# Three-band layout for the CIN weight products, descending field order for the F matrices, four field groups, chunk order swapped in the product turns, four-bank weight transposes

A Trainium2 kernel in raw Bass, reviewed for correctness before it was run.

## The reference

~~~python
import numpy as np
import jax
import jax.numpy as jnp
def _softmax(x, axis=-1):
    return jax.nn.softmax(x, axis=axis)
def _gelu(x):
    return jax.nn.gelu(x, approximate=True)
def _silu(x):
    return jax.nn.silu(x)
def _sigmoid(x):
    return jax.nn.sigmoid(x)
def _layernorm(x, axis=-1, eps=1e-05):
    m = jnp.mean(x, axis=axis, keepdims=True)
    v = jnp.var(x, axis=axis, keepdims=True)
    return (x - m) / jnp.sqrt(v + eps)
def _scatter_add(tgt, idx, src, axis=0):
    return tgt.at[idx].add(src)
def _segment_sum(src, seg, n):
    return jax.ops.segment_sum(src, seg, n)
kernel_name = 'mk_dlrm_tower_d1_rec_r8_7ae8a9'
def setup_inputs(seed: int=0):
    np.random.seed(seed)
    _w = jnp.asarray
    def _rec_inputs():
        import jax
        import jax.numpy as jnp
        _tk = jax.random.key(seed)
        dense_ctx = jax.random.normal(jax.random.fold_in(_tk, 190), (512, 16), jnp.float32)
        ids = jnp.stack([jax.random.randint(jax.random.fold_in(_tk, 200 + f), (512,), 0, v, jnp.int32) for f, v in enumerate([1250, 1000, 1000, 12500, 12500, 125000, 12500, 125000, 1250, 1000, 1000, 1000, 125000, 125000, 12500, 1250, 1000, 125000, 1000, 1000, 1000, 125000, 12500, 125000, 12500, 12500])], axis=1)
        tbl_0 = 0.05 * jax.random.normal(jax.random.fold_in(_tk, 500 + 0), (1250, 32), jnp.float32)
        tbl_1 = 0.05 * jax.random.normal(jax.random.fold_in(_tk, 500 + 1), (1000, 32), jnp.float32)
        tbl_2 = 0.05 * jax.random.normal(jax.random.fold_in(_tk, 500 + 2), (1000, 32), jnp.float32)
        tbl_3 = 0.05 * jax.random.normal(jax.random.fold_in(_tk, 500 + 3), (12500, 32), jnp.float32)
        tbl_4 = 0.05 * jax.random.normal(jax.random.fold_in(_tk, 500 + 4), (12500, 32), jnp.float32)
        tbl_5 = 0.05 * jax.random.normal(jax.random.fold_in(_tk, 500 + 5), (125000, 32), jnp.float32)
        tbl_6 = 0.05 * jax.random.normal(jax.random.fold_in(_tk, 500 + 6), (12500, 32), jnp.float32)
        tbl_7 = 0.05 * jax.random.normal(jax.random.fold_in(_tk, 500 + 7), (125000, 32), jnp.float32)
        tbl_8 = 0.05 * jax.random.normal(jax.random.fold_in(_tk, 500 + 8), (1250, 32), jnp.float32)
        tbl_9 = 0.05 * jax.random.normal(jax.random.fold_in(_tk, 500 + 9), (1000, 32), jnp.float32)
        tbl_10 = 0.05 * jax.random.normal(jax.random.fold_in(_tk, 500 + 10), (1000, 32), jnp.float32)
        tbl_11 = 0.05 * jax.random.normal(jax.random.fold_in(_tk, 500 + 11), (1000, 32), jnp.float32)
        tbl_12 = 0.05 * jax.random.normal(jax.random.fold_in(_tk, 500 + 12), (125000, 32), jnp.float32)
        tbl_13 = 0.05 * jax.random.normal(jax.random.fold_in(_tk, 500 + 13), (125000, 32), jnp.float32)
        tbl_14 = 0.05 * jax.random.normal(jax.random.fold_in(_tk, 500 + 14), (12500, 32), jnp.float32)
        tbl_15 = 0.05 * jax.random.normal(jax.random.fold_in(_tk, 500 + 15), (1250, 32), jnp.float32)
        tbl_16 = 0.05 * jax.random.normal(jax.random.fold_in(_tk, 500 + 16), (1000, 32), jnp.float32)
        tbl_17 = 0.05 * jax.random.normal(jax.random.fold_in(_tk, 500 + 17), (125000, 32), jnp.float32)
        tbl_18 = 0.05 * jax.random.normal(jax.random.fold_in(_tk, 500 + 18), (1000, 32), jnp.float32)
        tbl_19 = 0.05 * jax.random.normal(jax.random.fold_in(_tk, 500 + 19), (1000, 32), jnp.float32)
        tbl_20 = 0.05 * jax.random.normal(jax.random.fold_in(_tk, 500 + 20), (1000, 32), jnp.float32)
        tbl_21 = 0.05 * jax.random.normal(jax.random.fold_in(_tk, 500 + 21), (125000, 32), jnp.float32)
        tbl_22 = 0.05 * jax.random.normal(jax.random.fold_in(_tk, 500 + 22), (12500, 32), jnp.float32)
        tbl_23 = 0.05 * jax.random.normal(jax.random.fold_in(_tk, 500 + 23), (125000, 32), jnp.float32)
        tbl_24 = 0.05 * jax.random.normal(jax.random.fold_in(_tk, 500 + 24), (12500, 32), jnp.float32)
        tbl_25 = 0.05 * jax.random.normal(jax.random.fold_in(_tk, 500 + 25), (12500, 32), jnp.float32)
        _rk = jax.random.fold_in(_tk, 7)
        W_top1 = 0.0606339 * jax.random.normal(jax.random.fold_in(_tk, 801), (272, 512), jnp.float32)
        W_top2 = 0.0441942 * jax.random.normal(jax.random.fold_in(_tk, 802), (512, 256), jnp.float32)
        W_top3 = 0.0625 * jax.random.normal(jax.random.fold_in(_tk, 803), (256, 1), jnp.float32)
        b_top1 = jnp.zeros((512,), jnp.float32)
        b_top2 = jnp.zeros((256,), jnp.float32)
        return (dense_ctx, ids, tbl_0, tbl_1, tbl_2, tbl_3, tbl_4, tbl_5, tbl_6, tbl_7, tbl_8, tbl_9, tbl_10, tbl_11, tbl_12, tbl_13, tbl_14, tbl_15, tbl_16, tbl_17, tbl_18, tbl_19, tbl_20, tbl_21, tbl_22, tbl_23, tbl_24, tbl_25, W_top1, b_top1, W_top2, b_top2, W_top3)
    dense_ctx, ids, tbl_0, tbl_1, tbl_2, tbl_3, tbl_4, tbl_5, tbl_6, tbl_7, tbl_8, tbl_9, tbl_10, tbl_11, tbl_12, tbl_13, tbl_14, tbl_15, tbl_16, tbl_17, tbl_18, tbl_19, tbl_20, tbl_21, tbl_22, tbl_23, tbl_24, tbl_25, W_top1, b_top1, W_top2, b_top2, W_top3 = _rec_inputs()
    def _L0_rec_setup():
        import jax, jax.numpy as jnp
        import numpy as np
        M_FIELDS = 26
        H1 = 128
        H2 = 128
        BATCH = 256
        EMB_K = 32
        def _cin_layer(x_prev, x0, W, b):
            return jnp.einsum('bik,bjk,hij->bhk', x_prev, x0, W) + b[None, :, None]
        key = jax.random.key(seed)
        k0, k1, k2, k3, k4 = jax.random.split(key, 5)
        inputs = jax.random.normal(k0, (BATCH, M_FIELDS, EMB_K), dtype=jnp.float32)
        W1 = jax.random.normal(k1, (H1, M_FIELDS, M_FIELDS), dtype=jnp.float32) * 0.05
        b1 = jax.random.normal(k2, (H1,), dtype=jnp.float32) * 0.05
        W2 = jax.random.normal(k3, (H2, H1, M_FIELDS), dtype=jnp.float32) * 0.05
        b2 = jax.random.normal(k4, (H2,), dtype=jnp.float32) * 0.05
        return {'inputs': inputs, 'W1': W1, 'b1': b1, 'W2': W2, 'b2': b2}
    _L0_rec_all = _L0_rec_setup()
    _L0_rec_in = {k: v for k, v in _L0_rec_all.items() if k in ('W1', 'b1', 'W2', 'b2')}
    del _L0_rec_all
    return {'dense_ctx': dense_ctx, 'ids': ids, 'tbl_0': tbl_0, 'tbl_1': tbl_1, 'tbl_2': tbl_2, 'tbl_3': tbl_3, 'tbl_4': tbl_4, 'tbl_5': tbl_5, 'tbl_6': tbl_6, 'tbl_7': tbl_7, 'tbl_8': tbl_8, 'tbl_9': tbl_9, 'tbl_10': tbl_10, 'tbl_11': tbl_11, 'tbl_12': tbl_12, 'tbl_13': tbl_13, 'tbl_14': tbl_14, 'tbl_15': tbl_15, 'tbl_16': tbl_16, 'tbl_17': tbl_17, 'tbl_18': tbl_18, 'tbl_19': tbl_19, 'tbl_20': tbl_20, 'tbl_21': tbl_21, 'tbl_22': tbl_22, 'tbl_23': tbl_23, 'tbl_24': tbl_24, 'tbl_25': tbl_25, 'W_top1': W_top1, 'b_top1': b_top1, 'W_top2': W_top2, 'b_top2': b_top2, 'W_top3': W_top3, 'L0_rec_W1': _L0_rec_in['W1'], 'L0_rec_b1': _L0_rec_in['b1'], 'L0_rec_W2': _L0_rec_in['W2'], 'L0_rec_b2': _L0_rec_in['b2']}
def reference(dense_ctx, ids, tbl_0, tbl_1, tbl_2, tbl_3, tbl_4, tbl_5, tbl_6, tbl_7, tbl_8, tbl_9, tbl_10, tbl_11, tbl_12, tbl_13, tbl_14, tbl_15, tbl_16, tbl_17, tbl_18, tbl_19, tbl_20, tbl_21, tbl_22, tbl_23, tbl_24, tbl_25, W_top1, b_top1, W_top2, b_top2, W_top3, L0_rec_W1, L0_rec_b1, L0_rec_W2, L0_rec_b2):
    import jax
    import jax.numpy as jnp
    def _L0_rec_ref(inputs, W1, b1, W2, b2):
        import jax, jax.numpy as jnp
        import numpy as np
        M_FIELDS = 26
        H1 = 128
        H2 = 128
        BATCH = 256
        EMB_K = 32
        def _cin_layer(x_prev, x0, W, b):
            return jnp.einsum('bik,bjk,hij->bhk', x_prev, x0, W) + b[None, :, None]
        x1 = _cin_layer(inputs, inputs, W1, b1)
        x2 = _cin_layer(x1, inputs, W2, b2)
        res = jnp.concatenate([x1, x2], axis=1)
        return jnp.sum(res, axis=-1)
    e = jnp.stack([tbl_0[ids[:, 0]], tbl_1[ids[:, 1]], tbl_2[ids[:, 2]], tbl_3[ids[:, 3]], tbl_4[ids[:, 4]], tbl_5[ids[:, 5]], tbl_6[ids[:, 6]], tbl_7[ids[:, 7]], tbl_8[ids[:, 8]], tbl_9[ids[:, 9]], tbl_10[ids[:, 10]], tbl_11[ids[:, 11]], tbl_12[ids[:, 12]], tbl_13[ids[:, 13]], tbl_14[ids[:, 14]], tbl_15[ids[:, 15]], tbl_16[ids[:, 16]], tbl_17[ids[:, 17]], tbl_18[ids[:, 18]], tbl_19[ids[:, 19]], tbl_20[ids[:, 20]], tbl_21[ids[:, 21]], tbl_22[ids[:, 22]], tbl_23[ids[:, 23]], tbl_24[ids[:, 24]], tbl_25[ids[:, 25]]], axis=1)
    z = _L0_rec_ref(e, L0_rec_W1, L0_rec_b1, L0_rec_W2, L0_rec_b2)
    z = z.reshape(z.shape[0], -1)
    h = jnp.concatenate([z, dense_ctx], axis=1)
    h = jnp.maximum(h @ W_top1 + b_top1, 0.0)
    h = jnp.maximum(h @ W_top2 + b_top2, 0.0)
    y = h @ W_top3
    return y
_drawn_inputs = setup_inputs
def setup_inputs(seed=0):
    import zlib
    import numpy as np
    out = dict(_drawn_inputs(seed))
    spreads = {'b_top1': (0.0, 2.0), 'b_top2': (0.0, 0.8)}
    factors = {'tbl_0': 8.0,
     'tbl_1': 8.0,
     'tbl_2': 8.0,
     'tbl_3': 8.0,
     'tbl_4': 8.0,
     'tbl_5': 8.0,
     'tbl_6': 8.0,
     'tbl_7': 8.0,
     'tbl_8': 8.0,
     'tbl_9': 8.0,
     'tbl_10': 8.0,
     'tbl_11': 8.0,
     'tbl_12': 8.0,
     'tbl_13': 8.0,
     'tbl_14': 8.0,
     'tbl_15': 8.0,
     'tbl_16': 8.0,
     'tbl_17': 8.0,
     'tbl_18': 8.0,
     'tbl_19': 8.0,
     'tbl_20': 8.0,
     'tbl_21': 7.701,
     'tbl_22': 8.0,
     'tbl_23': 8.0,
     'tbl_24': 8.0,
     'tbl_25': 8.0,
     'L0_rec_W1': 8.0,
     'L0_rec_W2': 4.119,
     'dense_ctx': 5.77}
    for name, (base, spread) in spreads.items():
        noise = np.random.default_rng([zlib.crc32(name.encode()), seed]).standard_normal(out[name].shape)
        drawn = base * np.exp(spread * noise) if base else spread * noise
        out[name] = jnp.asarray(drawn.astype(out[name].dtype))
    for name, factor in factors.items():
        out[name] = (out[name] * factor).astype(out[name].dtype)
    return out
~~~

## The kernel before

This version passed the check below.

~~~python
import concourse.bass as bass
from concourse import mybir
from contextlib import ExitStack
P = 128
BATCH, FIELDS, EMB, HID = 512, 26, 32, 128
DENSE, TOP1, TOP2 = 16, 512, 256
TILES = BATCH // P
QUADS = P // EMB
STEPS = P // QUADS
def tri(m):
    return m * (m + 1) // 2
XF, CUT = 18, 13
ONE = FIELDS
Y_ROW = tri(CUT)
ROWS = (Y_ROW + tri(FIELDS - XF), tri(XF) - tri(CUT) + FIELDS)
LIN = tri(XF) - tri(CUT)
PAIRS = sum(ROWS)
SINGLES = (FIELDS + 1, FIELDS + 1 - CUT)
SLOTS = sum(SINGLES)
W_LIN = FIELDS + FIELDS - CUT
W_ONE = W_LIN + 1
W_MIX = W_ONE + 2
WSLOTS = W_MIX + FIELDS - XF
LO = 13
BAND0 = LO * LO
BANDS = BAND0 + (FIELDS - LO) * FIELDS
FW = BANDS + 1
GROUPS = [(0, 13), (13, 18), (18, 26)]
NG = len(GROUPS)
BANK_STEPS = (4, 8)
TURNS = STEPS // BANK_STEPS[1]
def t_slot(chunk, single):
    return single if chunk == 0 else SINGLES[0] + single - CUT
def w_slot(chunk, single):
    return single if chunk == 0 else FIELDS + single - CUT
def pair_row(m):
    if m >= XF:
        return 0, Y_ROW + tri(m - XF)
    return (0, tri(m)) if m < CUT else (1, tri(m) - tri(CUT))
def band_row(m):
    return m * LO if m < LO else BAND0 + (m - LO) * FIELDS
def program(nc, ids, tables, dense, W1, b1, W2, b2, Wt1, bt1, Wt2, bt2, Wt3, y):
    f32, i32 = mybir.dt.float32, mybir.dt.int32
    ALU, ACT = mybir.AluOpType, mybir.ActivationFunctionType
    ctx = ExitStack()
    with ctx:
        def sb(name, shape, dt=f32):
            return ctx.enter_context(nc.sbuf_tensor(name, shape, dt))
        def ps(name):
            return ctx.enter_context(nc.psum_tensor(name, [P, 512], f32))
        def sem(name):
            return ctx.enter_context(nc.semaphore(name))
        idx = sb("idx", [P, TILES, FIELDS], i32)
        rows = sb("rows", [P, TILES, FIELDS * EMB])
        eT = sb("eT", [P, STEPS, FIELDS])
        e_diag = sb("e_diag", [P, STEPS, FIELDS + 1, QUADS])
        region1 = sb("region1", [P, max(FIELDS * FW, WSLOTS * P + STEPS * PAIRS)])
        F = region1[:, 0:FIELDS * FW].rearrange("p (j n) -> p j n", n=FW)
        WT = region1[:, 0:WSLOTS * P].rearrange("p (s h) -> p s h", h=P)
        pairs = [sb("pairs", [P, STEPS, PAIRS])[:, :, :],
                 region1[:, WSLOTS * P:WSLOTS * P + STEPS * PAIRS].rearrange("p (s r) -> p s r", r=PAIRS)]
        region2 = sb("region2", [P, WSLOTS * P])
        w2 = region2[:, 0:HID * FIELDS].rearrange("p (i j) -> p i j", j=FIELDS)
        wsym = region2[:, :].rearrange("p (s r) -> p s r", r=P)
        region3 = sb("region3", [P, SLOTS * P])
        w2T = region3[:, 0:FIELDS * P].rearrange("p (j h) -> p j h", h=P)
        T = region3[:, :].rearrange("p (s n) -> p s n", n=P)
        w1 = sb("w1", [P, FIELDS, FIELDS])
        S = sb("S", [P, FW])
        ident = sb("ident", [P, P])
        wt1 = sb("wt1", [P, 2, TOP1])
        wt1d = sb("wt1d", [DENSE, TOP1])
        wt2 = sb("wt2", [P, TOP1 // P, TOP2])
        wt3 = sb("wt3", [P, TOP2 // P])
        bias = sb("bias", [P, 8])
        bias_k = sb("bias_k", [P, 2])
        dense_rows = sb("dense_rows", [P, TILES, DENSE])
        denseT = sb("denseT", [DENSE, TILES, STEPS, QUADS])
        z = sb("z", [P, 2, P])
        h1 = sb("h1", [P, TOP1 // P, P])
        h2 = sb("h2", [P, TOP2 // P, P])
        yrow = sb("yrow", [1, TILES, QUADS, STEPS])
        p_t = [[ps("p_t00"), ps("p_t01")], [ps("p_t10"), ps("p_t11")]]
        p_z2, p_h1, p_x, p_w = ps("p_z2"), ps("p_h1"), ps("p_x"), ps("p_w")
        p_w2 = [p_t[0][0], p_t[0][1], p_w, p_x]
        p_f = [p_t[1][0], p_t[1][1], p_z2, p_h1]
        p_wt = [p_w, p_x]
        ids_in, w1_in, w2_in, b1_in, small_in, dense_in, top_in = map(
            sem, ("ids_in", "w1_in", "w2_in", "b1_in", "small_in", "dense_in", "top_in"))
        field_in = [[sem(f"field_in{t}_{g}") for g in range(NG)] for t in range(TILES)]
        ident_zero, ident_ready = sem("ident_zero"), sem("ident_ready")
        diag_zero, static_ready = sem("diag_zero"), sem("static_ready")
        dense_t, dense_saved = sem("dense_t"), sem("dense_saved")
        w2t_done, w2t_saved = sem("w2t_done"), sem("w2t_saved")
        s_sum, s_ready = sem("s_sum"), sem("s_ready")
        f_done, f_saved = sem("f_done"), sem("f_saved")
        wsym_zero, wsym_part, wsym_base, wsym_ready = map(
            sem, ("wsym_zero", "wsym_part", "wsym_base", "wsym_ready"))
        wt_done = sem("wt_done")
        wt_saved = [sem("wt_saved_act"), sem("wt_saved_dve")]
        et_ready, pairs_ready, diag_ready = map(sem, ("et_ready", "pairs_ready", "diag_ready"))
        t_done = [sem("t0_done"), sem("t1_done")]
        t_saved = [sem("t0_saved"), sem("t1_saved")]
        z1_done, z2_done, z_saved = map(sem, ("z1_done", "z2_done", "z_saved"))
        h1_done, h1_saved, h2_done, h2_saved, y_done, y_saved = map(
            sem, ("h1_done", "h1_saved", "h2_done", "h2_saved", "y_done", "y_saved"))
        h1_saved_dve, h2_saved_dve = sem("h1_saved_dve"), sem("h2_saved_dve")
        bias_ready, out_done = sem("bias_ready"), sem("out_done")
        W2T_BANKS = -(-FIELDS // 4)
        WT_BANKS = -(-WSLOTS // 4)
        SMALL = 4
        LAST = TILES - 1
        BANKS = [STEPS // n for n in BANK_STEPS]
        def h1_sum(c):
            bank = (p_h1, p_w)[c // 2]
            return bank[:, c % 2 * P:(c % 2 + 1) * P]
        def h2_sum(c):
            return p_x[:, P:2 * P] if c == 0 else p_w[:, 3 * P:4 * P]
        block = ctx.enter_context(nc.Block())
        @block.sync
        def _(sp):
            sp.dma_start(idx[:, :, :], ids.rearrange("(t p) f -> p t f", p=P)).then_inc(ids_in, 16)
            sp.dma_start(region2[:, 0:HID * FIELDS], W2.rearrange("h i j -> h (i j)")).then_inc(w2_in, 16)
            sp.dma_start(wt1[:, :, :], Wt1[0:2 * P, :].rearrange("(c p) n -> p c n", p=P)).then_inc(top_in, 16)
            sp.dma_start(wt1d[:, :], Wt1[2 * P:2 * P + DENSE, :]).then_inc(top_in, 16)
            sp.dma_start(wt2[:, :, :], Wt2.rearrange("(c p) n -> p c n", p=P)).then_inc(top_in, 16)
            sp.dma_start(wt3[:, :], Wt3.rearrange("(c p) o -> p (c o)", p=P),
                         allow_slow_non_contiguous=True).then_inc(top_in, 16)
            sp.wait_ge(y_saved, TILES)
            sp.dma_start(y.rearrange("b o -> o b"), yrow[:, :, :, :].rearrange("o t q s -> o (t q s)")
                         ).then_inc(out_done, 16)
            sp.wait_ge(out_done, 16)
        @block.gpsimd
        def _(pool):
            nc.gpsimd.memset(ident[:, :], 0.0).then_inc(ident_zero, 1)
            pool.wait_ge(ident_zero, 1)
            nc.gpsimd.affine_select(out=ident[:, :], in_=ident[:, :], compare_op=ALU.not_equal, fill=1.0,
                                    base=0, pattern=[[-1, P]], channel_multiplier=1).then_inc(ident_ready, 1)
            pool.wait_ge(ids_in, 16)
            for t in range(TILES):
                for g, (f0, f1) in enumerate(GROUPS):
                    for f in range(f0, f1):
                        pool.indirect_dma_start(
                            rows[:, t, f * EMB:(f + 1) * EMB], None, tables[f],
                            bass.IndirectOffsetOnAxis(ap=idx[:, t, f:f + 1], axis=0),
                        ).then_inc(field_in[t][g], 16)
        @block.scalar
        def _(act):
            act.dma_start(S[:, BANDS:FW], b1.unsqueeze(1), allow_slow_non_contiguous=True).then_inc(b1_in, 16)
            act.dma_start(w1[:, :, :], W1).then_inc(w1_in, 16)
            act.dma_start(bias[:, 0:1], b1.unsqueeze(1), allow_slow_non_contiguous=True).then_inc(small_in, 16)
            act.dma_start(bias[:, 1:2], b2.unsqueeze(1), allow_slow_non_contiguous=True).then_inc(small_in, 16)
            act.dma_start(bias[:, 2:6], bt1.rearrange("(c p) -> p c", p=P),
                          allow_slow_non_contiguous=True).then_inc(small_in, 16)
            act.dma_start(bias[:, 6:8], bt2.rearrange("(c p) -> p c", p=P),
                          allow_slow_non_contiguous=True).then_inc(small_in, 16)
            act.dma_start(dense_rows[:, :, :], dense.rearrange("(t p) d -> p t d", p=P)).then_inc(dense_in, 16)
            def save_bank(t, chunk, i):
                n = BANKS[chunk] * t + i
                steps, ns = BANK_STEPS[chunk], SINGLES[chunk]
                col, s0 = i * steps * QUADS, t_slot(chunk, 0 if chunk == 0 else CUT)
                act.wait_ge(t_done[chunk], n + 1)
                nc.scalar.copy(
                    T[0:ROWS[chunk], s0:s0 + ns, col:col + steps * QUADS].rearrange("p s (b q) -> p s b q", q=QUADS),
                    p_t[chunk][i % 2][0:ROWS[chunk], 0:steps * ns * QUADS].rearrange(
                        "p (b s q) -> p s b q", b=steps, q=QUADS),
                ).then_inc(t_saved[chunk], 1)
            def save_turn(t, k):
                save_bank(t, 0, 2 * k)
                save_bank(t, 0, 2 * k + 1)
                save_bank(t, 1, k)
            def save_z(t):
                act.wait_ge(bias_ready, 1)
                if t:
                    act.wait_ge(h1_done, t)
                act.wait_ge(z1_done, t + 1)
                nc.scalar.activation(z[:, 0, :], p_x[:, 0:P], ACT.Identity, bias=bias_k[:, 0:1]).then_inc(z_saved, 1)
                act.wait_ge(z2_done, t + 1)
                nc.scalar.activation(z[:, 1, :], p_z2[:, 0:P], ACT.Identity, bias=bias_k[:, 1:2]).then_inc(z_saved, 1)
            def save_h1(t):
                act.wait_ge(h1_done, t + 1)
                if t:
                    act.wait_ge(h2_done, t)
                for c in range(TOP1 // P // (2 if t == LAST else 1)):
                    last = nc.scalar.activation(h1[:, c, :], h1_sum(c), ACT.Relu, bias=bias[:, 2 + c:3 + c])
                last.then_inc(h1_saved, 1)
            def save_h2(t):
                act.wait_ge(h2_done, t + 1)
                if t:
                    act.wait_ge(y_done, t)
                for c in range(TOP2 // P // (2 if t == LAST else 1)):
                    last = nc.scalar.activation(h2[:, c, :], h2_sum(c), ACT.Relu, bias=bias[:, 6 + c:7 + c])
                last.then_inc(h2_saved, 1)
            def save_y(t):
                act.wait_ge(y_done, t + 1)
                nc.scalar.copy(yrow[0:1, t, :, :],
                               p_x[0:1, 3 * P:4 * P].rearrange("o (s q) -> o q s", q=QUADS)).then_inc(y_saved, 1)
            def save_w2t(i):
                n = min(4, FIELDS - 4 * i)
                act.wait_ge(w2t_done, i + 1)
                nc.scalar.copy(w2T[:, 4 * i:4 * i + n, :],
                               p_w2[i % 4][:, 0:n * P].rearrange("p (j h) -> p j h", h=P)).then_inc(w2t_saved, 1)
            for i in range(W2T_BANKS):
                save_w2t(i)
            def base_weight(m):
                (chunk, r), a0 = pair_row(m), XF if m >= XF else 0
                return nc.scalar.copy(wsym[:, w_slot(chunk, m), r:r + m + 1 - a0],
                                      F[:, m, band_row(m) + a0:band_row(m) + m + 1])
            def z1_weight(m):
                (chunk, r), a0 = pair_row(m), XF if m >= XF else 0
                return nc.scalar.copy(wsym[:, W_ONE + chunk, r:r + m + 1 - a0],
                                      S[:, band_row(m) + a0:band_row(m) + m + 1])
            START = 12
            weights_left = list(range(FIELDS))
            for j in range(FIELDS):
                act.wait_ge(f_done, j + 1)
                nc.scalar.copy(F[:, j, :], p_f[j % 4][:, 0:FW]).then_inc(f_saved, 1)
                if j == START:
                    act.wait_ge(wsym_zero, 1)
                if j >= START:
                    act.wait_ge(f_saved, j)
                    for m in [m for m in weights_left if m < j][:3]:
                        weights_left.remove(m)
                        base_weight(m)
                        z1_weight(m)
            act.wait_ge(f_saved, FIELDS)
            for m in weights_left:
                base_weight(m)
                z1_weight(m)
            nc.scalar.copy(wsym[:, W_LIN, LIN:LIN + FIELDS], F[:, :, BANDS])
            nc.scalar.copy(wsym[:, W_MIX:WSLOTS, LIN:LIN + XF],
                           S[:, band_row(XF):BANDS].rearrange("p (m l) -> p m l", l=FIELDS)[:, :, 0:XF]
                           ).then_inc(wsym_base, 1)
            act.wait_ge(dense_t, 1)
            nc.scalar.copy(denseT[:, :, :, :],
                           p_x[0:DENSE, :].rearrange("d (t q s) -> d t s q", t=TILES, q=QUADS)).then_inc(dense_saved, 1)
            for k in range(TURNS):
                save_turn(0, k)
            act.wait_ge(wsym_ready, 1)
            for i in range(0, WT_BANKS, 2):
                n = min(4, WSLOTS - 4 * i)
                act.wait_ge(wt_done, i + 1)
                nc.scalar.copy(WT[0:ROWS[0], 4 * i:4 * i + n, :],
                               p_wt[0][0:ROWS[0], 0:n * P].rearrange("p (s h) -> p s h", h=P)).then_inc(wt_saved[0], 1)
            for t in range(1, TILES):
                save_z(t - 1)
                save_turn(t, 0)
                save_h1(t - 1)
                save_turn(t, 1)
                save_h2(t - 1)
                save_turn(t, 2)
                save_y(t - 1)
                save_turn(t, 3)
            save_z(TILES - 1)
            save_h1(TILES - 1)
            save_h2(TILES - 1)
            save_y(TILES - 1)
        @block.vector
        def _(dve):
            dve.wait_ge(w1_in, 16)
            nc.vector.tensor_tensor(
                S[:, 0:BAND0].rearrange("p (m l) -> p m l", l=LO), w1[:, 0:LO, 0:LO],
                w1[:, 0:LO, 0:LO].rearrange("p l m -> p m l"), ALU.add)
            nc.vector.tensor_tensor(
                S[:, BAND0:BANDS].rearrange("p (m l) -> p m l", l=FIELDS), w1[:, LO:FIELDS, :],
                w1[:, :, LO:FIELDS].rearrange("p l m -> p m l"), ALU.add).then_inc(s_sum, 1)
            dve.wait_ge(s_sum, 1)
            w1f = w1[:, :, :].rearrange("p l m -> p (l m)")
            nc.vector.tensor_copy(S[:, 0:BAND0:LO + 1], w1f[:, 0:LO * FIELDS:FIELDS + 1])
            nc.vector.tensor_copy(S[:, BAND0 + LO:BANDS:FIELDS + 1],
                                  w1f[:, LO * (FIELDS + 1)::FIELDS + 1]).then_inc(s_ready, 1)
            nc.vector.memset(e_diag[:, :, :, :], 0.0).then_inc(diag_zero, 1)
            dve.wait_ge(diag_zero, 1)
            for q in range(QUADS):
                last = nc.vector.memset(e_diag[q * EMB:(q + 1) * EMB, :, ONE, q], 1.0)
            last.then_inc(static_ready, 1)
            dve.wait_ge(small_in, 16 * SMALL)
            nc.vector.tensor_scalar(bias_k[:, :], bias[:, 0:2], float(EMB), None, ALU.mult).then_inc(bias_ready, 1)
            def group(t, g):
                f0, f1 = GROUPS[g]
                dve.wait_ge(field_in[t][g], 16 * (f1 - f0))
                if t and g == 0:
                    dve.wait_ge(diag_ready, t)
                nc.vector.transpose(eT[:, :, f0:f1].rearrange("p b f -> p f b"),
                                    rows[:, t, f0 * EMB:f1 * EMB].rearrange("p (f k) -> p f k", k=EMB)
                                    ).then_inc(et_ready, 1)
                dve.wait_ge(et_ready, NG * t + g + 1)
                if t == 1 and g == 0:
                    dve.wait_ge(wsym_ready, 1)
                if t >= 2 and g == 0:
                    dve.wait_ge(t_done[1], BANKS[1] * (t - 1))
                for m in range(f0, f1):
                    (chunk, r), a0 = pair_row(m), XF if m >= XF else 0
                    r += chunk * ROWS[0]
                    last = nc.vector.tensor_tensor(
                        pairs[t % 2][:, :, r:r + m + 1 - a0], eT[:, :, a0:m + 1],
                        eT[:, :, m:m + 1].to_broadcast([P, STEPS, m + 1 - a0]), ALU.mult)
                last.then_inc(pairs_ready, 1)
            def singles(t):
                if t:
                    dve.wait_ge(t_done[1], BANKS[1] * t)
                nc.vector.tensor_copy(pairs[t % 2][:, :, ROWS[0] + LIN:PAIRS], eT[:, :, :])
                for q in range(QUADS):
                    part = slice(q * EMB, (q + 1) * EMB)
                    last = nc.vector.tensor_copy(e_diag[part, :, 0:FIELDS, q], eT[part, :, :])
                last.then_inc(diag_ready, 1)
            def block_rows(block_, m0, m1):
                if m1 <= LO:
                    return block_[:, m0 * LO:m1 * LO].rearrange("p (m l) -> p m l", l=LO)
                return block_[:, band_row(m0):band_row(m0) + (m1 - m0) * FIELDS].rearrange("p (m l) -> p m l", l=FIELDS)
            def column(m0, m1, a0, a1, b):
                w = LO if m1 <= LO else FIELDS
                part = F[:, a0:a1, band_row(m0):band_row(m0) + (m1 - m0) * w]
                return part.rearrange("p a (m l) -> p m a l", l=w)[:, :, :, b]
            def bands(c0):
                return [(a, b) for a, b in ((c0, LO), (max(c0, LO), FIELDS)) if a < b]
            def weights(b):
                (chunk, r), a0 = pair_row(b), XF if b >= XF else 0
                return a0, lambda c0, c1, a1: wsym[:, w_slot(chunk, c0):w_slot(chunk, c1 - 1) + 1, r:r + a1 - a0]
            def symmetrize():
                dve.wait_ge(wsym_zero, 1)
                dve.wait_ge(f_saved, FIELDS)
                for b in range(FIELDS - 1):
                    a0, dst = weights(b)
                    src = band_row(b)
                    for c0, c1 in bands(b + 1):
                        nc.vector.tensor_tensor(dst(c0, c1, b + 1), F[:, c0:c1, src + a0:src + b + 1],
                                                block_rows(F[:, b, :], c0, c1)[:, :, a0:b + 1], ALU.add)
                for c in range(XF, FIELDS):
                    r = pair_row(c)[1]
                    src = band_row(c)
                    last = nc.vector.tensor_tensor(
                        wsym[:, 0:XF, r:r + c + 1 - XF], F[:, 0:XF, src + XF:src + c + 1],
                        F[:, XF:c + 1, src:src + XF].rearrange("p b a -> p a b"), ALU.add)
                last.then_inc(wsym_part, 1)
                dve.wait_ge(wsym_part, 1)
                dve.wait_ge(wsym_base, 1)
                for b in range(1, FIELDS):
                    a0, dst = weights(b)
                    if b > a0:
                        for c0, c1 in bands(b):
                            nc.vector.tensor_tensor(dst(c0, c1, b), dst(c0, c1, b), column(c0, c1, a0, b, b), ALU.add)
                for c in range(XF + 1, FIELDS):
                    r = pair_row(c)[1]
                    dst = wsym[:, 0:XF, r:r + c - XF]
                    last = nc.vector.tensor_tensor(
                        dst, dst, block_rows(F[:, c, :], XF, c)[:, :, 0:XF].rearrange("p b a -> p a b"), ALU.add)
                last.then_inc(wsym_ready, 1)
            dve.wait_ge(w2t_done, W2T_BANKS)
            nc.vector.memset(region2[:, :], 0.0).then_inc(wsym_zero, 1)
            for g in range(NG):
                group(0, g)
            singles(0)
            symmetrize()
            for i in range(1, WT_BANKS, 2):
                n = min(4, WSLOTS - 4 * i)
                dve.wait_ge(wt_done, i + 1)
                nc.vector.tensor_copy(WT[0:ROWS[0], 4 * i:4 * i + n, :],
                                      p_wt[1][0:ROWS[0], 0:n * P].rearrange("p (s h) -> p s h", h=P)
                                      ).then_inc(wt_saved[1], 1)
            for t in range(1, TILES):
                for g in range(NG):
                    group(t, g)
                singles(t)
            dve.wait_ge(h1_done, TILES)
            dve.wait_ge(h2_done, LAST)
            for c in (2, 3):
                last = nc.vector.tensor_scalar(h1[:, c, :], h1_sum(c), bias[:, 2 + c:3 + c], 0.0, ALU.add, ALU.max)
            last.then_inc(h1_saved_dve, 1)
            dve.wait_ge(h2_done, TILES)
            dve.wait_ge(y_done, LAST)
            nc.vector.tensor_scalar(h2[:, 1, :], h2_sum(1), bias[:, 7:8], 0.0, ALU.add, ALU.max).then_inc(h2_saved_dve, 1)
        @block.tensor
        def _(pe):
            pe.wait_ge(ident_ready, 1)
            pe.wait_ge(w2_in, 16)
            for i in range(W2T_BANKS):
                if i >= 4:
                    pe.wait_ge(w2t_saved, i - 3)
                for j in range(4 * i, min(4 * i + 4, FIELDS)):
                    last = nc.tensor.transpose(p_w2[i % 4][:, (j % 4) * P:(j % 4 + 1) * P], w2[:, :, j], ident[:, :])
                last.then_inc(w2t_done, 1)
            pe.wait_ge(s_ready, 1)
            pe.wait_ge(b1_in, 16)
            for j in range(FIELDS):
                if j % 4 == 0:
                    pe.wait_ge(w2t_saved, j // 4 + 1)
                if j >= 4:
                    pe.wait_ge(f_saved, j - 3)
                nc.tensor.matmul(p_f[j % 4][:, 0:FW], w2T[:, j, :], S[:, :], start=True, stop=True).then_inc(f_done, 1)
            pe.wait_ge(dense_in, 16)
            for t in range(TILES):
                last = nc.tensor.matmul(p_x[0:DENSE, t * P:(t + 1) * P], dense_rows[:, t, :], ident[:, :],
                                        start=True, stop=True)
            last.then_inc(dense_t, 1)
            def products(t, chunk, i):
                n = BANKS[chunk] * t + i
                if n >= 2:
                    pe.wait_ge(t_saved[chunk], n - 1)
                w, steps = SINGLES[chunk] * QUADS, BANK_STEPS[chunk]
                r0, s0 = chunk * ROWS[0], chunk * CUT
                for b in range(steps):
                    s = i * steps + b
                    last = nc.tensor.matmul(
                        p_t[chunk][i % 2][0:ROWS[chunk], b * w:(b + 1) * w], pairs[t % 2][:, s, r0:r0 + ROWS[chunk]],
                        e_diag[:, s, s0:FIELDS + 1, :].rearrange("p j q -> p (j q)"), start=True, stop=True)
                last.then_inc(t_done[chunk], 1)
            def turn(t, k):
                if k == 0:
                    pe.wait_ge(pairs_ready, NG * (t + 1))
                    pe.wait_ge(diag_ready, t + 1)
                    if t == 0:
                        pe.wait_ge(f_saved, FIELDS)
                products(t, 0, 2 * k)
                products(t, 0, 2 * k + 1)
                products(t, 1, k)
            def weighted(out, terms):
                for n, (w, s, chunk) in enumerate(terms):
                    last = nc.tensor.matmul(out, WT[0:ROWS[chunk], w, :], T[0:ROWS[chunk], s, :],
                                            start=(n == 0), stop=(n == len(terms) - 1))
                return last
            def z_sums(t):
                for chunk in (0, 1):
                    pe.wait_ge(t_saved[chunk], BANKS[chunk] * (t + 1))
                if t:
                    pe.wait_ge(y_saved, t)
                    pe.wait_ge(z_saved, 2 * t)
                weighted(p_x[:, 0:P],
                         [(W_ONE, t_slot(0, ONE), 0), (W_ONE + 1, t_slot(1, ONE), 1)]
                         + [(W_MIX + c - XF, t_slot(1, c), 1) for c in range(XF, FIELDS)]).then_inc(z1_done, 1)
                weighted(p_z2[:, 0:P],
                         [(w_slot(0, c), t_slot(0, c), 0) for c in range(FIELDS)]
                         + [(w_slot(1, c), t_slot(1, c), 1) for c in range(CUT, FIELDS)]
                         + [(W_LIN, t_slot(1, ONE), 1)]).then_inc(z2_done, 1)
            def h1_sums(t):
                if t == 0:
                    pe.wait_ge(top_in, 16 * 4)
                    pe.wait_ge(dense_saved, 1)
                if t:
                    pe.wait_ge(h1_saved, t)
                    pe.wait_ge(h2_saved, t)
                terms = [(wt1d[:, :], denseT[:, t, :, :].rearrange("d s q -> d (s q)")),
                         (wt1[:, 0, :], z[:, 0, :]), (wt1[:, 1, :], z[:, 1, :])]
                for n, (w, x) in enumerate(terms):
                    if n:
                        pe.wait_ge(z_saved, 2 * t + n)
                    for c in range(TOP1 // P):
                        last = nc.tensor.matmul(h1_sum(c), w[:, c * P:(c + 1) * P], x,
                                                start=(n == 0 and c % 2 == 0), stop=(n == 2), skip_group_check=True)
                last.then_inc(h1_done, 1)
            def h2_sums(t):
                pe.wait_ge(h1_saved, t + 1)
                if t == LAST:
                    pe.wait_ge(h1_saved_dve, 1)
                for c in range(TOP2 // P):
                    for k in range(TOP1 // P):
                        last = nc.tensor.matmul(h2_sum(c), wt2[:, k, c * P:(c + 1) * P], h1[:, k, :],
                                                start=(k == 0), stop=(k == TOP1 // P - 1))
                last.then_inc(h2_done, 1)
            def y_sums(t):
                pe.wait_ge(h2_saved, t + 1)
                if t == LAST:
                    pe.wait_ge(h2_saved_dve, 1)
                for k in range(TOP2 // P):
                    last = nc.tensor.matmul(p_x[0:1, 3 * P:4 * P], wt3[:, k:k + 1], h2[:, k, :],
                                            start=(k == 0), stop=(k == TOP2 // P - 1))
                last.then_inc(y_done, 1)
            for k in range(TURNS):
                turn(0, k)
            pe.wait_ge(wsym_ready, 1)
            pe.wait_ge(wsym_base, 1)
            pe.wait_ge(dense_saved, 1)
            for i in range(WT_BANKS):
                if i >= 2:
                    pe.wait_ge(wt_saved[i % 2], i // 2)
                for s in range(4 * i, min(4 * i + 4, WSLOTS)):
                    last = nc.tensor.transpose(p_wt[i % 2][0:ROWS[0], (s % 4) * P:(s % 4 + 1) * P],
                                               wsym[:, s, 0:ROWS[0]], ident[:, :])
                last.then_inc(wt_done, 1)
            pe.wait_ge(wt_saved[0], -(-WT_BANKS // 2))
            pe.wait_ge(wt_saved[1], WT_BANKS // 2)
            z_sums(0)
            for t in range(1, TILES):
                turn(t, 0)
                h1_sums(t - 1)
                turn(t, 1)
                h2_sums(t - 1)
                turn(t, 2)
                y_sums(t - 1)
                turn(t, 3)
                z_sums(t)
            h1_sums(TILES - 1)
            h2_sums(TILES - 1)
            y_sums(TILES - 1)
def kernel(**inputs):
    import numpy as np
    import concourse.bacc as bacc
    from concourse.bass_utils import run_bass_kernel_spmd
    nc = bacc.Bacc("TRN2", target_bir_lowering=False, num_devices=1)
    arrays = {}
    def dram(name):
        a = np.ascontiguousarray(inputs[name])
        arrays[f"in_{name}"] = a
        return nc.dram_tensor(f"in_{name}", a.shape, mybir.dt.from_np(a.dtype), kind="ExternalInput").ap()
    y = nc.dram_tensor("out_y", (BATCH, 1), mybir.dt.float32, kind="ExternalOutput").ap()
    program(nc, dram("ids"), [dram(f"tbl_{f}") for f in range(FIELDS)], dram("dense_ctx"),
            dram("L0_rec_W1"), dram("L0_rec_b1"), dram("L0_rec_W2"), dram("L0_rec_b2"),
            dram("W_top1"), dram("b_top1"), dram("W_top2"), dram("b_top2"), dram("W_top3"), y)
    result = run_bass_kernel_spmd(nc, [arrays], core_ids=[0])
    return result.results[0]["out_y"]
~~~

## The change

The change shrinks the symmetrised first-layer matrix from two bands to three, so each F product has 452 columns instead of 508. It builds F from the last field downwards, so that DVE can form the sums for fields 9 to 25 while ScalarE is still evacuating the rest. The last fields become a small fourth gather group, and the single-field copies are split to match. Chunk 1 runs before chunk 0 in each turn so that the z1 sum can start early, and the weight transposes rotate over four PSUM banks, with one tile-1 pair group moved ahead of the DVE evacuations.

~~~diff
--- before.py
+++ after.py
@@ -20,13 +20,15 @@
 W_LIN = FIELDS + FIELDS - CUT
 W_ONE = W_LIN + 1
 W_MIX = W_ONE + 2
 WSLOTS = W_MIX + FIELDS - XF
-LO = 13
-BAND0 = LO * LO
-BANDS = BAND0 + (FIELDS - LO) * FIELDS
+BAND = [(0, 9), (9, 18), (18, 26)]
+BAND_AT = [0]
+for m0_, m1_ in BAND:
+    BAND_AT.append(BAND_AT[-1] + (m1_ - m0_) * m1_)
+BANDS = BAND_AT[-1]
 FW = BANDS + 1
-GROUPS = [(0, 13), (13, 18), (18, 26)]
+GROUPS = [(0, 13), (13, 18), (18, 24), (24, 26)]
 NG = len(GROUPS)
 BANK_STEPS = (4, 8)
 TURNS = STEPS // BANK_STEPS[1]
 def t_slot(chunk, single):
@@ -36,10 +38,13 @@
 def pair_row(m):
     if m >= XF:
         return 0, Y_ROW + tri(m - XF)
     return (0, tri(m)) if m < CUT else (1, tri(m) - tri(CUT))
+def band_of(m):
+    return next(n for n, (m0, m1) in enumerate(BAND) if m0 <= m < m1)
 def band_row(m):
-    return m * LO if m < LO else BAND0 + (m - LO) * FIELDS
+    n = band_of(m)
+    return BAND_AT[n] + (m - BAND[n][0]) * BAND[n][1]
 def program(nc, ids, tables, dense, W1, b1, W2, b2, Wt1, bt1, Wt2, bt2, Wt3, y):
     f32, i32 = mybir.dt.float32, mybir.dt.int32
     ALU, ACT = mybir.AluOpType, mybir.ActivationFunctionType
     ctx = ExitStack()
@@ -62,9 +67,9 @@
         region2 = sb("region2", [P, WSLOTS * P])
         w2 = region2[:, 0:HID * FIELDS].rearrange("p (i j) -> p i j", j=FIELDS)
         wsym = region2[:, :].rearrange("p (s r) -> p s r", r=P)
         region3 = sb("region3", [P, SLOTS * P])
-        w2T = region3[:, 0:FIELDS * P].rearrange("p (j h) -> p j h", h=P)
+        w2T = region3[:, 0:FIELDS * P].rearrange("p (n h) -> p n h", h=P)
         T = region3[:, :].rearrange("p (s n) -> p s n", n=P)
         w1 = sb("w1", [P, FIELDS, FIELDS])
         S = sb("S", [P, FW])
         ident = sb("ident", [P, P])
@@ -83,9 +88,9 @@
         p_t = [[ps("p_t00"), ps("p_t01")], [ps("p_t10"), ps("p_t11")]]
         p_z2, p_h1, p_x, p_w = ps("p_z2"), ps("p_h1"), ps("p_x"), ps("p_w")
         p_w2 = [p_t[0][0], p_t[0][1], p_w, p_x]
         p_f = [p_t[1][0], p_t[1][1], p_z2, p_h1]
-        p_wt = [p_w, p_x]
+        p_wt = [p_w, p_x, p_z2, p_h1]
         ids_in, w1_in, w2_in, b1_in, small_in, dense_in, top_in = map(
             sem, ("ids_in", "w1_in", "w2_in", "b1_in", "small_in", "dense_in", "top_in"))
         field_in = [[sem(f"field_in{t}_{g}") for g in range(NG)] for t in range(TILES)]
         ident_zero, ident_ready = sem("ident_zero"), sem("ident_ready")
@@ -96,9 +101,9 @@
         f_done, f_saved = sem("f_done"), sem("f_saved")
         wsym_zero, wsym_part, wsym_base, wsym_ready = map(
             sem, ("wsym_zero", "wsym_part", "wsym_base", "wsym_ready"))
         wt_done = sem("wt_done")
-        wt_saved = [sem("wt_saved_act"), sem("wt_saved_dve")]
+        wt_saved = [sem(f"wt_saved{n}") for n in range(4)]
         et_ready, pairs_ready, diag_ready = map(sem, ("et_ready", "pairs_ready", "diag_ready"))
         t_done = [sem("t0_done"), sem("t1_done")]
         t_saved = [sem("t0_saved"), sem("t1_saved")]
         z1_done, z2_done, z_saved = map(sem, ("z1_done", "z2_done", "z_saved"))
@@ -108,8 +113,9 @@
         bias_ready, out_done = sem("bias_ready"), sem("out_done")
         W2T_BANKS = -(-FIELDS // 4)
         WT_BANKS = -(-WSLOTS // 4)
         SMALL = 4
+        SUM_EARLY = 9
         LAST = TILES - 1
         BANKS = [STEPS // n for n in BANK_STEPS]
         def h1_sum(c):
             bank = (p_h1, p_w)[c // 2]
@@ -165,11 +171,11 @@
                     p_t[chunk][i % 2][0:ROWS[chunk], 0:steps * ns * QUADS].rearrange(
                         "p (b s q) -> p s b q", b=steps, q=QUADS),
                 ).then_inc(t_saved[chunk], 1)
             def save_turn(t, k):
+                save_bank(t, 1, k)
                 save_bank(t, 0, 2 * k)
                 save_bank(t, 0, 2 * k + 1)
-                save_bank(t, 1, k)
             def save_z(t):
                 act.wait_ge(bias_ready, 1)
                 if t:
                     act.wait_ge(h1_done, t)
@@ -210,22 +216,23 @@
                 (chunk, r), a0 = pair_row(m), XF if m >= XF else 0
                 return nc.scalar.copy(wsym[:, W_ONE + chunk, r:r + m + 1 - a0],
                                       S[:, band_row(m) + a0:band_row(m) + m + 1])
             START = 12
-            weights_left = list(range(FIELDS))
-            for j in range(FIELDS):
-                act.wait_ge(f_done, j + 1)
-                nc.scalar.copy(F[:, j, :], p_f[j % 4][:, 0:FW]).then_inc(f_saved, 1)
-                if j == START:
+            copied = 0
+            for n in range(FIELDS):
+                j = FIELDS - 1 - n
+                act.wait_ge(f_done, n + 1)
+                nc.scalar.copy(F[:, j, :], p_f[n % 4][:, 0:FW]).then_inc(f_saved, 1)
+                if n == START:
                     act.wait_ge(wsym_zero, 1)
-                if j >= START:
-                    act.wait_ge(f_saved, j)
-                    for m in [m for m in weights_left if m < j][:3]:
-                        weights_left.remove(m)
-                        base_weight(m)
-                        z1_weight(m)
+                if n >= START:
+                    act.wait_ge(f_saved, n)
+                    for _ in range(min(2, n - copied)):
+                        base_weight(FIELDS - 1 - copied)
+                        z1_weight(FIELDS - 1 - copied)
+                        copied += 1
             act.wait_ge(f_saved, FIELDS)
-            for m in weights_left:
+            for m in range(FIELDS - 1 - copied, -1, -1):
                 base_weight(m)
                 z1_weight(m)
             nc.scalar.copy(wsym[:, W_LIN, LIN:LIN + FIELDS], F[:, :, BANDS])
             nc.scalar.copy(wsym[:, W_MIX:WSLOTS, LIN:LIN + XF],
@@ -236,13 +243,13 @@
                            p_x[0:DENSE, :].rearrange("d (t q s) -> d t s q", t=TILES, q=QUADS)).then_inc(dense_saved, 1)
             for k in range(TURNS):
                 save_turn(0, k)
             act.wait_ge(wsym_ready, 1)
-            for i in range(0, WT_BANKS, 2):
+            for i in [i for i in range(WT_BANKS) if i % 4 < 3]:
                 n = min(4, WSLOTS - 4 * i)
                 act.wait_ge(wt_done, i + 1)
                 nc.scalar.copy(WT[0:ROWS[0], 4 * i:4 * i + n, :],
-                               p_wt[0][0:ROWS[0], 0:n * P].rearrange("p (s h) -> p s h", h=P)).then_inc(wt_saved[0], 1)
+                               p_wt[i % 4][0:ROWS[0], 0:n * P].rearrange("p (s h) -> p s h", h=P)).then_inc(wt_saved[i % 4], 1)
             for t in range(1, TILES):
                 save_z(t - 1)
                 save_turn(t, 0)
                 save_h1(t - 1)
@@ -257,19 +264,19 @@
             save_y(TILES - 1)
         @block.vector
         def _(dve):
             dve.wait_ge(w1_in, 16)
-            nc.vector.tensor_tensor(
-                S[:, 0:BAND0].rearrange("p (m l) -> p m l", l=LO), w1[:, 0:LO, 0:LO],
-                w1[:, 0:LO, 0:LO].rearrange("p l m -> p m l"), ALU.add)
-            nc.vector.tensor_tensor(
-                S[:, BAND0:BANDS].rearrange("p (m l) -> p m l", l=FIELDS), w1[:, LO:FIELDS, :],
-                w1[:, :, LO:FIELDS].rearrange("p l m -> p m l"), ALU.add).then_inc(s_sum, 1)
+            for n, (m0, m1) in enumerate(BAND):
+                last = nc.vector.tensor_tensor(
+                    S[:, BAND_AT[n]:BAND_AT[n + 1]].rearrange("p (m l) -> p m l", l=m1), w1[:, m0:m1, 0:m1],
+                    w1[:, 0:m1, m0:m1].rearrange("p l m -> p m l"), ALU.add)
+            last.then_inc(s_sum, 1)
             dve.wait_ge(s_sum, 1)
             w1f = w1[:, :, :].rearrange("p l m -> p (l m)")
-            nc.vector.tensor_copy(S[:, 0:BAND0:LO + 1], w1f[:, 0:LO * FIELDS:FIELDS + 1])
-            nc.vector.tensor_copy(S[:, BAND0 + LO:BANDS:FIELDS + 1],
-                                  w1f[:, LO * (FIELDS + 1)::FIELDS + 1]).then_inc(s_ready, 1)
+            for n, (m0, m1) in enumerate(BAND):
+                last = nc.vector.tensor_copy(S[:, BAND_AT[n] + m0:BAND_AT[n + 1]:m1 + 1],
+                                             w1f[:, m0 * (FIELDS + 1):(m1 - 1) * (FIELDS + 1) + 1:FIELDS + 1])
+            last.then_inc(s_ready, 1)
             nc.vector.memset(e_diag[:, :, :, :], 0.0).then_inc(diag_zero, 1)
             dve.wait_ge(diag_zero, 1)
             for q in range(QUADS):
                 last = nc.vector.memset(e_diag[q * EMB:(q + 1) * EMB, :, ONE, q], 1.0)
@@ -287,46 +294,48 @@
                 dve.wait_ge(et_ready, NG * t + g + 1)
                 if t == 1 and g == 0:
                     dve.wait_ge(wsym_ready, 1)
                 if t >= 2 and g == 0:
-                    dve.wait_ge(t_done[1], BANKS[1] * (t - 1))
+                    dve.wait_ge(t_done[0], BANKS[0] * (t - 1))
                 for m in range(f0, f1):
                     (chunk, r), a0 = pair_row(m), XF if m >= XF else 0
                     r += chunk * ROWS[0]
                     last = nc.vector.tensor_tensor(
                         pairs[t % 2][:, :, r:r + m + 1 - a0], eT[:, :, a0:m + 1],
                         eT[:, :, m:m + 1].to_broadcast([P, STEPS, m + 1 - a0]), ALU.mult)
                 last.then_inc(pairs_ready, 1)
-            def singles(t):
-                if t:
-                    dve.wait_ge(t_done[1], BANKS[1] * t)
-                nc.vector.tensor_copy(pairs[t % 2][:, :, ROWS[0] + LIN:PAIRS], eT[:, :, :])
+            def singles(t, f0, f1):
+                if t and f0 == 0:
+                    dve.wait_ge(t_done[0], BANKS[0] * t)
+                r = ROWS[0] + LIN
+                nc.vector.tensor_copy(pairs[t % 2][:, :, r + f0:r + f1], eT[:, :, f0:f1])
                 for q in range(QUADS):
                     part = slice(q * EMB, (q + 1) * EMB)
-                    last = nc.vector.tensor_copy(e_diag[part, :, 0:FIELDS, q], eT[part, :, :])
-                last.then_inc(diag_ready, 1)
+                    last = nc.vector.tensor_copy(e_diag[part, :, f0:f1, q], eT[part, :, f0:f1])
+                if f1 == FIELDS:
+                    last.then_inc(diag_ready, 1)
             def block_rows(block_, m0, m1):
-                if m1 <= LO:
-                    return block_[:, m0 * LO:m1 * LO].rearrange("p (m l) -> p m l", l=LO)
-                return block_[:, band_row(m0):band_row(m0) + (m1 - m0) * FIELDS].rearrange("p (m l) -> p m l", l=FIELDS)
+                w = BAND[band_of(m0)][1]
+                return block_[:, band_row(m0):band_row(m0) + (m1 - m0) * w].rearrange("p (m l) -> p m l", l=w)
             def column(m0, m1, a0, a1, b):
-                w = LO if m1 <= LO else FIELDS
+                w = BAND[band_of(m0)][1]
                 part = F[:, a0:a1, band_row(m0):band_row(m0) + (m1 - m0) * w]
                 return part.rearrange("p a (m l) -> p m a l", l=w)[:, :, :, b]
             def bands(c0):
-                return [(a, b) for a, b in ((c0, LO), (max(c0, LO), FIELDS)) if a < b]
+                return [(max(c0, m0), m1) for m0, m1 in BAND if c0 < m1]
             def weights(b):
                 (chunk, r), a0 = pair_row(b), XF if b >= XF else 0
                 return a0, lambda c0, c1, a1: wsym[:, w_slot(chunk, c0):w_slot(chunk, c1 - 1) + 1, r:r + a1 - a0]
+            def sum_two(b):
+                a0, dst = weights(b)
+                src = band_row(b)
+                for c0, c1 in bands(b + 1):
+                    nc.vector.tensor_tensor(dst(c0, c1, b + 1), F[:, c0:c1, src + a0:src + b + 1],
+                                            block_rows(F[:, b, :], c0, c1)[:, :, a0:b + 1], ALU.add)
             def symmetrize():
-                dve.wait_ge(wsym_zero, 1)
                 dve.wait_ge(f_saved, FIELDS)
-                for b in range(FIELDS - 1):
-                    a0, dst = weights(b)
-                    src = band_row(b)
-                    for c0, c1 in bands(b + 1):
-                        nc.vector.tensor_tensor(dst(c0, c1, b + 1), F[:, c0:c1, src + a0:src + b + 1],
-                                                block_rows(F[:, b, :], c0, c1)[:, :, a0:b + 1], ALU.add)
+                for b in range(SUM_EARLY - 1, -1, -1):
+                    sum_two(b)
                 for c in range(XF, FIELDS):
                     r = pair_row(c)[1]
                     src = band_row(c)
                     last = nc.vector.tensor_tensor(
@@ -347,22 +356,32 @@
                         dst, dst, block_rows(F[:, c, :], XF, c)[:, :, 0:XF].rearrange("p b a -> p a b"), ALU.add)
                 last.then_inc(wsym_ready, 1)
             dve.wait_ge(w2t_done, W2T_BANKS)
             nc.vector.memset(region2[:, :], 0.0).then_inc(wsym_zero, 1)
-            for g in range(NG):
-                group(0, g)
-            singles(0)
+            group(0, 0)
+            group(0, 1)
+            dve.wait_ge(f_saved, FIELDS - SUM_EARLY)
+            for b in range(FIELDS - 2, SUM_EARLY - 1, -1):
+                sum_two(b)
+            group(0, 2)
+            singles(0, 0, 24)
+            group(0, 3)
+            singles(0, 24, FIELDS)
             symmetrize()
-            for i in range(1, WT_BANKS, 2):
-                n = min(4, WSLOTS - 4 * i)
+            group(1, 0)
+            for i in range(3, WT_BANKS, 4):
                 dve.wait_ge(wt_done, i + 1)
-                nc.vector.tensor_copy(WT[0:ROWS[0], 4 * i:4 * i + n, :],
-                                      p_wt[1][0:ROWS[0], 0:n * P].rearrange("p (s h) -> p s h", h=P)
-                                      ).then_inc(wt_saved[1], 1)
+                nc.vector.tensor_copy(WT[0:ROWS[0], 4 * i:4 * i + 4, :],
+                                      p_wt[3][0:ROWS[0], :].rearrange("p (s h) -> p s h", h=P)
+                                      ).then_inc(wt_saved[3], 1)
             for t in range(1, TILES):
-                for g in range(NG):
-                    group(t, g)
-                singles(t)
+                if t > 1:
+                    group(t, 0)
+                group(t, 1)
+                group(t, 2)
+                singles(t, 0, 24)
+                group(t, 3)
+                singles(t, 24, FIELDS)
             dve.wait_ge(h1_done, TILES)
             dve.wait_ge(h2_done, LAST)
             for c in (2, 3):
                 last = nc.vector.tensor_scalar(h1[:, c, :], h1_sum(c), bias[:, 2 + c:3 + c], 0.0, ALU.add, ALU.max)
@@ -376,10 +395,11 @@
             pe.wait_ge(w2_in, 16)
             for i in range(W2T_BANKS):
                 if i >= 4:
                     pe.wait_ge(w2t_saved, i - 3)
-                for j in range(4 * i, min(4 * i + 4, FIELDS)):
-                    last = nc.tensor.transpose(p_w2[i % 4][:, (j % 4) * P:(j % 4 + 1) * P], w2[:, :, j], ident[:, :])
+                for n in range(4 * i, min(4 * i + 4, FIELDS)):
+                    last = nc.tensor.transpose(p_w2[i % 4][:, (n % 4) * P:(n % 4 + 1) * P],
+                                               w2[:, :, FIELDS - 1 - n], ident[:, :])
                 last.then_inc(w2t_done, 1)
             pe.wait_ge(s_ready, 1)
             pe.wait_ge(b1_in, 16)
             for j in range(FIELDS):
@@ -410,29 +430,29 @@
                     pe.wait_ge(pairs_ready, NG * (t + 1))
                     pe.wait_ge(diag_ready, t + 1)
                     if t == 0:
                         pe.wait_ge(f_saved, FIELDS)
+                products(t, 1, k)
                 products(t, 0, 2 * k)
                 products(t, 0, 2 * k + 1)
-                products(t, 1, k)
-            def weighted(out, terms):
-                for n, (w, s, chunk) in enumerate(terms):
-                    last = nc.tensor.matmul(out, WT[0:ROWS[chunk], w, :], T[0:ROWS[chunk], s, :],
-                                            start=(n == 0), stop=(n == len(terms) - 1))
-                return last
             def z_sums(t):
-                for chunk in (0, 1):
-                    pe.wait_ge(t_saved[chunk], BANKS[chunk] * (t + 1))
+                pe.wait_ge(t_saved[1], BANKS[1] * (t + 1))
                 if t:
                     pe.wait_ge(y_saved, t)
                     pe.wait_ge(z_saved, 2 * t)
-                weighted(p_x[:, 0:P],
-                         [(W_ONE, t_slot(0, ONE), 0), (W_ONE + 1, t_slot(1, ONE), 1)]
-                         + [(W_MIX + c - XF, t_slot(1, c), 1) for c in range(XF, FIELDS)]).then_inc(z1_done, 1)
-                weighted(p_z2[:, 0:P],
-                         [(w_slot(0, c), t_slot(0, c), 0) for c in range(FIELDS)]
+                for n, (w, c) in enumerate([(W_ONE + 1, ONE)] + [(W_MIX + c - XF, c) for c in range(XF, FIELDS)]):
+                    nc.tensor.matmul(p_x[:, 0:P], WT[0:ROWS[1], w, :], T[0:ROWS[1], t_slot(1, c), :],
+                                     start=(n == 0), stop=False)
+                pe.wait_ge(t_saved[0], BANKS[0] * (t + 1))
+                nc.tensor.matmul(p_x[:, 0:P], WT[0:ROWS[0], W_ONE, :], T[0:ROWS[0], t_slot(0, ONE), :],
+                                 start=False, stop=True).then_inc(z1_done, 1)
+                terms = ([(w_slot(0, c), t_slot(0, c), 0) for c in range(FIELDS)]
                          + [(w_slot(1, c), t_slot(1, c), 1) for c in range(CUT, FIELDS)]
-                         + [(W_LIN, t_slot(1, ONE), 1)]).then_inc(z2_done, 1)
+                         + [(W_LIN, t_slot(1, ONE), 1)])
+                for n, (w, s, chunk) in enumerate(terms):
+                    last = nc.tensor.matmul(p_z2[:, 0:P], WT[0:ROWS[chunk], w, :], T[0:ROWS[chunk], s, :],
+                                            start=(n == 0), stop=(n == len(terms) - 1))
+                last.then_inc(z2_done, 1)
             def h1_sums(t):
                 if t == 0:
                     pe.wait_ge(top_in, 16 * 4)
                     pe.wait_ge(dense_saved, 1)
@@ -470,16 +490,16 @@
             pe.wait_ge(wsym_ready, 1)
             pe.wait_ge(wsym_base, 1)
             pe.wait_ge(dense_saved, 1)
             for i in range(WT_BANKS):
-                if i >= 2:
-                    pe.wait_ge(wt_saved[i % 2], i // 2)
+                if i >= 4:
+                    pe.wait_ge(wt_saved[i % 4], i // 4)
                 for s in range(4 * i, min(4 * i + 4, WSLOTS)):
-                    last = nc.tensor.transpose(p_wt[i % 2][0:ROWS[0], (s % 4) * P:(s % 4 + 1) * P],
+                    last = nc.tensor.transpose(p_wt[i % 4][0:ROWS[0], (s % 4) * P:(s % 4 + 1) * P],
                                                wsym[:, s, 0:ROWS[0]], ident[:, :])
                 last.then_inc(wt_done, 1)
-            pe.wait_ge(wt_saved[0], -(-WT_BANKS // 2))
-            pe.wait_ge(wt_saved[1], WT_BANKS // 2)
+            for n in range(4):
+                pe.wait_ge(wt_saved[n], len(range(n, WT_BANKS, 4)))
             z_sums(0)
             for t in range(1, TILES):
                 turn(t, 0)
                 h1_sums(t - 1)
~~~

## The check

The check is the build for the chip, then a run in the instruction-level simulator with its race detector on. The run must end, and the outputs must be finite and agree with the reference within bounds. The ways it can end:

A. it passes
B. a data race: two accesses to the same memory (SBUF, PSUM or DRAM) that nothing orders, a PSUM bank conflict among them
C. a semaphore race: a wait that different increments can meet, or an increment or clear that is not ordered with a wait and can change what the wait sees
D. deadlock or hang: instructions wait on each other for ever, whether the build finds the cycle, the simulator stops, or the run times out
E. NaN or inf turns up in an output or on the way
F. wrong values: finite, but they differ from the reference by more than the check allows
G. a read of memory that was never written or still holds another tile's data, or an access out of bounds
H. the build refuses the kernel: no space, an operand or instruction that the hardware rules do not allow, or a check of the builder such as low-precision accumulation
I. the chip stops the program with an error

## The review, before the run

**Band layout.** `BAND_AT` is 0, 81, 243, 451, so `FW` = 452, which fits one PSUM bank.
- F takes 26·452 = 11752 words of `region1`, whose size stays 13856.
- The diagonal slices give 9, 9 and 8 elements on both sides: S offsets 0..80 step 10, 90..242 step 19, 261..450 step 27.
- `bands`, `block_rows` and `column` always stay inside one band, and the index taken (a ≤ b ≤ c) is below that band's width. Single-row pieces such as (8,9) and (17,18) are consistent.
- `S[:, band_row(XF):BANDS]` is 208 = 8·26, as the W_MIX copy needs.

**Reversed F.** PE puts `w2[:, :, FIELDS - 1 - n]` into slot n, multiplies slot n into `p_f[n % 4]`, and ScalarE stores it to `F[:, 25 - n]`.
- Bank reuse waits for `f_saved` ≥ j−3, which matches four banks.
- Base copies take field 25−`copied` with `copied` < n, after `act.wait_ge(f_saved, n)`. `copied` ends at 25 and the tail loop does m = 0.

**Early sums (least trusted place).** `dve.wait_ge(f_saved, FIELDS - SUM_EARLY)` is 17, so n = 0..16 and F rows 25..9 are present.
- `sum_two(b)` for b = 24..9 reads only row b and rows above it. Rows 8..0 follow after `f_saved` = 26.
- The direct `wsym_zero` wait is gone from DVE. ScalarE waits for it after copy n = 12, before copies 13 to 16, so `f_saved` ≥ 17 implies the memset. The `et_ready` wait in `group(0, 0)` also follows the memset on the same queue.
- ScalarE writes `wsym` at the same time, but at (slot m, rows of pair m) and slots 39..49. DVE writes (slot c > b, rows of pair b). The elements are disjoint. The second pass still waits for `wsym_part` and `wsym_base`.

**Groups and singles.** `field_in` totals are 208, 80, 96 and 32, each waited for in full.
- `et_ready` is called in order: 1..4 for tile 0, 5 for the early `group(1, 0)`. PE waits for `pairs_ready` 4(t+1).
- `singles(t, 0, 24)` runs after group 2's `et_ready` wait and reads no column that group 3 has yet to write. `diag_ready` is raised once per tile, by the second call.
- Tile 1's pairs overlay F. `group(1, 0)` waits for `wsym_ready`, and DVE has already waited for `wsym_base`, so all F readers are finished. WT (words 0..6399) does not meet `pairs[1]`.

**Chunk swap.** Chunk 0 is now last in each turn, and the DVE waits move to `t_done[0]`, 8t and 8(t−1). PE order puts chunk 1's last bank ahead of that. ScalarE saves in the same order, so no cycle forms with two banks per chunk.

**z1.** The chunk-1 terms start after `t_saved[1]` = 4(t+1) and read slots 32..40, while ScalarE still writes chunk-0 slots 0..26.
- Before the first write to `p_x`, PE waits for `y_saved` and `z_saved`; nothing else in that bank is live.
- Only one `start` opens the group and the final chunk-0 term closes it. No other matmul enters `p_x` in between, so the accumulate-bit rule in the Trainium skill's PSUM page holds.

**Weight transposes.** There are 13 banks.
- ScalarE takes i % 4 < 3, with counts 4, 3, 3. DVE takes 3, 7, 11, count 3. The final waits are 4, 3, 3, 3.
- From i = 4 PE waits for `wt_saved[i % 4]` ≥ i//4, exactly the previous user.
- `p_z2` and `p_h1` were free since `f_saved` = 26; `p_x` since `dense_saved`.
- PE may stall at i = 7 for DVE, which is in `group(1, 0)`; that needs only DMA and earlier signals, so it ends.

**Unwritten reads and numerics.** `wsym` is zeroed, S and F are fully written, and all 233 pair rows are written. Only fp32 summation order changes.

Chances: A 0.91, B 0.04, C 0.01, D 0.01, E 0.005, F 0.01, G 0.005, H 0.01, I 0.00.

Forecast: A.

## The result

The version passed the check.

## Which parts matter

Each of these was run through the same check:

- the change without its part at lines 169 to 244 (from `save_bank(t, 0, 2 * k)`) of the kernel before: read memory that it had not written, or went out of bounds ("RuntimeError: Attempt to read data for sbuf tensor region1 (id: 10) accessed memory that's uninitialized")
- the change without its part at lines 380 to 481 (from `for j in range(4 * i, min(4 * i + 4, FIELDS)):`) of the kernel before: read memory that it had not written, or went out of bounds ("RuntimeError: Attempt to read data for psum tensor p_z2 (id: 5) accessed memory that's partially uninitialized")

## Why

**F rows, filled from 25 down.** Three engines must agree on the reversed order.
- PE transposes `w2[:, :, FIELDS - 1 - n]` into slot n, and ScalarE stores product n with `nc.scalar.copy(F[:, j, :], p_f[n % 4][:, 0:FW])` at `j = FIELDS - 1 - n`.
- DVE waits with `dve.wait_ge(f_saved, FIELDS - SUM_EARLY)`, which is 17. Copies n = 0..16 have then written rows 25..9.
- The early `sum_two(b)` calls run b = 24..9. Each reads row b and rows above it, so every row read is present.

The first run with a part left out bears on this. With lines 169 to 244 left as before, ScalarE stores rows 0..16 in its first 17 copies. DVE then starts at b = 24, which reads rows 24 and 25. The tool reported an uninitialised read of `region1`, where F lies. The message names no instruction. By the code, ScalarE's copies out of F read only saved rows, and every other later `region1` reader stands behind `sum_two`, so `sum_two` is the reader that fits. That version would also have left `wt_saved[1]` and `wt_saved[2]` without increments, but the read came first.

**Weight transposes over four banks.** PE, ScalarE and DVE each compute the bank for themselves.
- PE writes `p_wt[i % 4]`. ScalarE drains i % 4 in 0..2, and DVE drains i = 3, 7, 11.
- From i = 4, PE waits for `wt_saved[i % 4]` to reach `i // 4`, which is the drain of that bank's previous user.
- The final waits, `len(range(n, WT_BANKS, 4))`, are 4, 3, 3 and 3. These match the 13 drains.

The second run left PE's part out, so PE rotated over `p_w` and `p_x` only. At i = 2 PE wrote `p_w`, while ScalarE read 512 columns of `p_wt[2]`, which is `p_z2`. The F products had written only 452 columns of that bank (`FW`), so 60 were never written. That agrees with the reported "partially uninitialized" on `p_z2`.

**Zeroing of `wsym`.** The direct `dve.wait_ge(wsym_zero, 1)` before the sums is gone. ScalarE waits for `wsym_zero` after copy n = 12, so `f_saved` ≥ 17 implies the memset has finished.

**Chunk swap.** Chunk 0 now ends each turn, so the reuse waits moved to `dve.wait_ge(t_done[0], BANKS[0] * t)` and its partner with `(t - 1)`. Had they stayed on `t_done[1]`, DVE could have overwritten `pairs` or `e_diag` while PE's last two chunk-0 banks of the tile were still reading. Not run.

**Split z1 sum.** The chunk-1 terms wait for `t_saved[1]` and read slots 32..40. The chunk-0 term waits for `t_saved[0]` and closes the group. Between the first matmul, with `start=(n == 0)`, and the closing one, PE issues nothing else into `p_x`.

**Early `group(1, 0)`.** It writes `pairs[1]`, which overlays F. It waits for `wsym_ready`, which DVE raises only after waiting for `wsym_base`, so both engines have finished reading F.

**What is not settled.** Each run dropped one engine's whole share of the change. Both stopped at an unwritten read, before the z1 sum. By the code, the second had by then run past its mismatched F order and tile 0's mismatched chunk order without an error. The chunk swap, the split sum, the fourth group and the exact value 17 were not tested alone. For these the passing run and the reading of the code are the evidence.

## On a chip

The pass shows order and values in the simulator; nothing shown measures whether the earlier sums and the four-bank rotation save time on a chip. The gathers of a group share one semaphore, and the Trainium skill's page "DMA: Bandwidth & Descriptors" says only the full count means the data has landed. The code waits for that full count with `16 * (f1 - f0)`, but no chip run is shown.

## The review in hindsight

The forecast of a pass was right. The deciding step was the count for the early sums: "is 17, so n = 0..16 and F rows 25..9 are present", set against "`sum_two(b)` for b = 24..9 reads only row b and rows above it". The review also called this the least trusted place, and the first run with a part left out failed on `region1`, the buffer read there.

The count of drains per bank, 4, 3, 3 and 3, with PE waiting for "exactly the previous user", closed the second risk, which the second run exercised. The review checked those waits by number. It did not remark that `p_z2` and `p_h1` still held only 452 written columns when they joined the rotation. That is what made a mismatched bank visible as an unwritten read.

## What to carry to other kernels

When a change reverses the order in which a buffer is filled and lets a reader start on a partial count, list the rows that the count guarantees and the rows that the first reader touches. When a bank rotation widens, compare the bank index on every engine that uses it, since each computes its own. In both runs shown, changing all engines but one ended in a read of memory that had not been written.
